# A change to a kernel

A Trainium2 kernel in raw Bass for eight cores. Each change is traced through the code before it is run; then its result is given, and at the end why.

## The inputs

From the reference program:

~~~python
kernel_name = 'mk_seq_preln_d1_jaxref_1024_a85ac7'
def setup_inputs(seed: int = 0):
    np.random.seed(seed)
    _w = jnp.asarray
    def _L0_attn_setup():
        import jax, jax.numpy as jnp
        import numpy as np
        N_HEAD = 16
        key = jax.random.key(seed)
        ks = jax.random.split(key, 5)
        B, T, C = (4, 1024, 1024)
        d = C // N_HEAD
        x = jax.random.normal(ks[0], (B, T, C), dtype=jnp.float32)
        w_attn = jax.random.normal(ks[1], (C, 3 * C), dtype=jnp.float32) * 0.02
        w_proj = jax.random.normal(ks[2], (C, C), dtype=jnp.float32) * 0.02
        embk = 0.02 * jax.random.normal(ks[3], (T, d), dtype=jnp.float32)
        embv = 0.02 * jax.random.normal(ks[4], (T, d), dtype=jnp.float32)
        return {'x': x, 'w_attn': w_attn, 'w_proj': w_proj, 'embk': embk, 'embv': embv}
    _L0_attn_in = _L0_attn_setup()
    def _L0_ffn_setup():
        import jax, jax.numpy as jnp
        import numpy as np
        B, S, D, H, E = (4, 2048, 1024, 2048, 8)
        key = jax.random.key(seed)
        ks = jax.random.split(key, 8)
        scale = 0.02
        return {'x': jax.random.normal(ks[0], (B, S, D), dtype=jnp.float32), 'Wr': jax.random.normal(ks[1], (D, E), dtype=jnp.float32) * scale, 'br': jnp.zeros((E,), dtype=jnp.float32), 'W1': jax.random.normal(ks[2], (E, D, H), dtype=jnp.float32) * scale, 'b1': jnp.zeros((E, H), dtype=jnp.float32), 'W2': jax.random.normal(ks[3], (E, H, D), dtype=jnp.float32) * scale, 'b2': jnp.zeros((E, D), dtype=jnp.float32)}
    _L0_ffn_in = _L0_ffn_setup()
    _d = {
        "L0_attn_x": _L0_attn_in["x"],
        "L0_attn_w_attn": _L0_attn_in["w_attn"],
        "L0_attn_w_proj": _L0_attn_in["w_proj"],
        "L0_attn_embk": _L0_attn_in["embk"],
        "L0_attn_embv": _L0_attn_in["embv"],
        "L0_ffn_Wr": _L0_ffn_in["Wr"],
        "L0_ffn_br": _L0_ffn_in["br"],
        "L0_ffn_W1": _L0_ffn_in["W1"],
        "L0_ffn_b1": _L0_ffn_in["b1"],
        "L0_ffn_W2": _L0_ffn_in["W2"],
        "L0_ffn_b2": _L0_ffn_in["b2"],
    }
    _x0 = _d["L0_attn_x"]
    _d["L0_attn_x"] = jax.random.normal(jax.random.fold_in(jax.random.key(seed), 1), (8, 2048, 1024), dtype=_x0.dtype)
    del _x0
    return _d
~~~

## The kernel

This version passes the check below. Parts that the changes do not touch are left out, as marked.

~~~python
import numpy as np
import ml_dtypes
import concourse.bass as bass
import concourse.mybir as mybir
from concourse.bass_utils import run_bass_kernel_spmd
from concourse.bass import AP
from contextlib import ExitStack
F32 = mybir.dt.float32
U32 = mybir.dt.uint32
I32 = mybir.dt.int32
BF16 = mybir.dt.bfloat16
AF = mybir.ActivationFunctionType
ALU = mybir.AluOpType
AXX = mybir.AxisListType.X
T = 2048
C = 1024
NT = 16
HD = 2048
NE = 8
NEGBIG = -1.0e30
NV = 256
NU = 128
ND = 1024
NK = 1152
WR = 1280
PAD = 384
NSLOT = 8
R_AHEAD = 9
Y_LAG = 8
REL = 2
NB = 15
NA = 8
XW = 1040
OUT = 1 << 20
NCONST = 14 * 16
NCROW = 8 + 7 + 64 + NB
WP = 4
FP = 16
class Ring:
    def __init__(self, size):
        self.at = {}
        self.uses = [0] * size
        self.n = 0
    def take(self, key):
        k = self.n % len(self.uses)
        self.n += 1
        self.at[key] = (k, self.uses[k])
        self.uses[k] += 1
def first_key(i):
    return max(0, (i - 8) * 128)
def chunks(n):
    return [(c, min(c + 512, n)) for c in range(0, n, 512)]
def projection_order():
    order = [("xtr", t, 0) for t in range(4)]
    for g in range(4):
        groups = [("q", g, p) for p in range(8)] + [("k", g, p) for p in range(8)] + [("v", g, s) for s in range(8)]
        for n, group in enumerate(groups):
            order.append(group)
            if g < 3 and n in (3, 8, 13, 18):
                order.append(("xtr", 4 * g + 4 + (n - 3) // 5, 0))
    return order
def distances(i):
    return min(i + 1, 8) * 128
def attention_order():
    order = [("r", v, c) for v in range(R_AHEAD) for c in range(len(chunks(distances(v // 16))))]
# ... lines 66 to 112 left out
def build():
    nc = bass.Bass("TRN2", target_bir_lowering=False)
    x_in = nc.dram_tensor("x", [T, C], F32, kind="ExternalInput").ap()
    w_attn = nc.dram_tensor("w_attn", [C, 3 * C], F32, kind="ExternalInput").ap()
    w_proj = nc.dram_tensor("w_proj", [C, C], F32, kind="ExternalInput").ap()
    ekr_in = nc.dram_tensor("ekr", [64, ND], F32, kind="ExternalInput").ap()
    evr_in = nc.dram_tensor("evr", [ND, 64], F32, kind="ExternalInput").ap()
    wr_in = nc.dram_tensor("wr", [128, 64], F32, kind="ExternalInput").ap()
    br_in = nc.dram_tensor("br", [1, NE], F32, kind="ExternalInput").ap()
    w1_in = nc.dram_tensor("w1", [NE * 128, 8 * HD], F32, kind="ExternalInput").ap()
    b1_in = nc.dram_tensor("b1", [NE * 128, 16], F32, kind="ExternalInput").ap()
    w2_in = nc.dram_tensor("w2", [NE * 128, 16 * C], F32, kind="ExternalInput").ap()
    b2_in = nc.dram_tensor("b2", [NE, C], F32, kind="ExternalInput").ap()
    eye_bf = nc.dram_tensor("eye_bf", [128, 128], BF16, kind="ExternalInput").ap()
    crow_in = nc.dram_tensor("crow", [1, NCROW], F32, kind="ExternalInput").ap()
    pcol_in = nc.dram_tensor("pcol", [128, 2], F32, kind="ExternalInput").ap()
    tokid_in = nc.dram_tensor("tokid", [128, NT], I32, kind="ExternalInput").ap()
    upper_in = nc.dram_tensor("upper", [128, 128], BF16, kind="ExternalInput").ap()
    y_out = nc.dram_tensor("y", [T, C], F32, kind="ExternalOutput").ap()
    xs_w = nc.dram_tensor("xs", [NB * 256, XW // 2], I32, kind="Internal").ap()
    xs = xs_w.bitcast(BF16)
    btab = nc.dram_tensor("btab", [40, C], BF16, kind="Internal").ap()
    x_spill = nc.dram_tensor("x_spill", [T, C], F32, kind="Internal").ap()
    rs = nc.dram_tensor("rs", [NSLOT * 2 * 128, WR], BF16, kind="Internal").ap()
    bm = nc.dram_tensor("bm", [NSLOT * 2 * 128, WR], BF16, kind="Internal").ap()
# ... lines 138 to 146 left out
        elif kind in ("q", "v", "r"):
            rbanks.take((kind, a, b))
        elif kind == "xtr":
            tbanks.take((kind, a))
        elif kind == "t":
            tbanks.take((kind, a))
            grp_no[a] = len(grp_no)
        elif kind in ("yt", "xt"):
            tbanks.take((kind, a))
        elif kind == "proj":
            for dc in range(2):
                banks.take((kind, a, dc))
        elif kind == "lg":
            banks.take((kind, a))
    bank_of = {key: (k, use) for key, (k, use) in banks.at.items()}
    bank_of.update({key: (2 + k, use) for key, (k, use) in rbanks.at.items()})
    with ExitStack() as gctx:
        E = gctx.enter_context
        def sem(name):
            return E(nc.semaphore(name))
        eye_sb = E(nc.sbuf_tensor("eye_sb", [128, 128], BF16))
        upper_sb = E(nc.sbuf_tensor("upper_sb", [128, 128], BF16))
        onesm_sb = E(nc.sbuf_tensor("onesm_sb", [128, 128], BF16))
        crow_sb = E(nc.sbuf_tensor("crow_sb", [128, NCROW], F32))
        pcol_sb = E(nc.sbuf_tensor("pcol_sb", [128, 2], F32))
        tokid_sb = E(nc.sbuf_tensor("tokid_sb", [128, NT], I32))
        br_sb = E(nc.sbuf_tensor("br_sb", [128, NE], F32))
        wr_sb = E(nc.sbuf_tensor("wr_sb", [128, 64], BF16))
        b1a_sb = E(nc.sbuf_tensor("b1a_sb", [128, NE * 16], F32))
        ekr_sb = E(nc.sbuf_tensor("ekr_sb", [128, ND], BF16))
        evf_sb = E(nc.sbuf_tensor("evf_sb", [128, 64], F32))
        st_sb = E(nc.sbuf_tensor("st_sb", [128, 64], F32))
        cst_sb = E(nc.sbuf_tensor("cst_sb", [128, 8], F32))
        mx_sb = E(nc.sbuf_tensor("mx_sb", [128, 2 * 16], F32))
        sum_sb = E(nc.sbuf_tensor("sum_sb", [128, 2 * 16], F32))
        ysc_sb = E(nc.sbuf_tensor("ysc_sb", [128, 2 * 16], F32))
        lg_sb = E(nc.sbuf_tensor("lg_sb", [128, 128], F32))
        xt_sb = E(nc.sbuf_tensor("xt_sb", [128, 2 * C], F32))
        s_const = sem("s_const")
        s_ms = sem("s_ms")
        s_fill = sem("s_fill")
        s_neg = sem("s_neg")
        s_zero = sem("s_zero")
        s_xsz = sem("s_xsz")
        s_x = [sem(f"s_x{k}") for k in range(2)]
        s_st = sem("s_st")
        s_rs = sem("s_rs")
        s_xn = sem("s_xn")
        s_wq = [sem(f"s_wq{k}") for k in range(3)]
        s_full = [sem(f"s_full{k}") for k in range(4)]
        s_free = [sem(f"s_free{k}") for k in range(4)]
        s_tfull = [sem(f"s_tfull{k}") for k in range(2)]
        s_tfree = [sem(f"s_tfree{k}") for k in range(2)]
        s_rw = [sem(f"s_rw{k}") for k in range(4)]
        s_rd = [sem(f"s_rd{k}") for k in range(3)]
        s_tab = sem("s_tab")
        s_exp = sem("s_exp")
        s_pw = [sem(f"s_pw{k}") for k in range(4)]
        s_bt = [sem(f"s_bt{k}") for k in range(3)]
        s_av = sem("s_av")
        s_ysd = sem("s_ysd")
        s_ys = sem("s_ys")
        s_wp = sem("s_wp")
        s_xq = [sem(f"s_xq{k}") for k in range(2)]
        s_spill = [sem(f"s_spill{k}") for k in range(2)]
        s_xn2 = sem("s_xn2")
        s_btab = sem("s_btab")
        s_bst = sem("s_bst")
        s_bld = sem("s_bld")
        s_rt = sem("s_rt")
        s_rexp = sem("s_rexp")
        s_rank = sem("s_rank")
        s_scat = sem("s_scat")
        s_wf = [sem(f"s_wf{k}") for k in range(4)]
        s_w1 = [sem(f"s_w1{k}") for k in range(2)]
        s_w2 = [sem(f"s_w2{k}") for k in range(2)]
        s_b1 = sem("s_b1")
        s_xr = [sem(f"s_xr{k}") for k in range(3)]
        s_xt = sem("s_xt")
        s_xb = sem("s_xb")
        s_meta = sem("s_meta")
        s_xg = [sem(f"s_xg{k}") for k in range(3)]
        s_h = sem("s_h")
        s_relu = sem("s_relu")
        s_o = sem("s_o")
        s_ev = sem("s_ev")
        s_y = [sem(f"s_y{k}") for k in range(3)]
        with ExitStack() as actx:
            A = actx.enter_context
            q_sb = A(nc.sbuf_tensor("q_sb", [128, NT * XW], BF16))
            pt_sb = A(nc.sbuf_tensor("pt_sb", [128, 3 * 1024], BF16))
            neg_sb = A(nc.sbuf_tensor("neg_sb", [128, 128], BF16))
            evr_sb = A(nc.sbuf_tensor("evr_sb", [128, 8 * 64], BF16))
            gap_sb = A(nc.sbuf_tensor("gap_sb", [128, 128], BF16))
            k_sb = A(nc.sbuf_tensor("k_sb", [128, 8 * T], BF16))
            v_sb = A(nc.sbuf_tensor("v_sb", [128, 16 * C], BF16))
            with ExitStack() as p1:
                B = p1.enter_context
                xnT = B(nc.sbuf_tensor("xnT", [128, 2 * 8 * 512], BF16))
                wqkv_sb = B(nc.sbuf_tensor("wqkv_sb", [128, 8 * 3072], BF16))
                xn_sb = B(nc.sbuf_tensor("xn_sb", [128, 2 * C], BF16))
                zero_sb = B(nc.sbuf_tensor("zero_sb", [128, WR // 2], BF16))
                fill_sb = B(nc.sbuf_tensor("fill_sb", [128, XW], BF16))
                btab_sb = B(nc.sbuf_tensor("btab_sb", [40, C], BF16))
                bt32_sb = B(nc.sbuf_tensor("bt32_sb", [40, C], F32))
            rel_sb = A(nc.sbuf_tensor("rel_sb", [128, 6 * (PAD + NK)], BF16))
            prv_sb = A(nc.sbuf_tensor("prv_sb", [128, 4 * ND], BF16))
            s_sb = A(nc.sbuf_tensor("s_sb", [128, 2 * T], F32))
            p_sb = A(nc.sbuf_tensor("p_sb", [128, 2 * 2 * T], BF16))
            bt_sb = A(nc.sbuf_tensor("bt_sb", [128, 6 * ND], BF16))
            wproj_sb = A(nc.sbuf_tensor("wproj_sb", [128, 8 * C], BF16))
            y_sb = A(nc.sbuf_tensor("y_sb", [128, C], BF16))
            yT_sb = A(nc.sbuf_tensor("yT_sb", [128, C], BF16))
            ps_s = [A(nc.psum_tensor(f"ps_s{k}", [128, 512], F32)) for k in range(4)]
            ps_t = [A(nc.psum_tensor(f"ps_t{k}", [128, 1024], BF16)) for k in range(2)]
            ps_y = [A(nc.psum_tensor(f"ps_y{k}", [128, 512], F32)) for k in range(2)]
        with ExitStack() as fctx:
            A = fctx.enter_context
            hT_sb = A(nc.sbuf_tensor("hT_sb", [128, 2 * 4096], BF16))
            xg_sb = A(nc.sbuf_tensor("xg_sb", [128, 3 * 2 * C], F32))
            w_sb = A(nc.sbuf_tensor("w_sb", [128, 2 * 32768], BF16))
            ohx_sb = A(nc.sbuf_tensor("ohx_sb", [40, NB * 128], BF16))
            bias_sb = A(nc.sbuf_tensor("bias_sb", [40, C], BF16))
            b1_sb = A(nc.sbuf_tensor("b1_sb", [128, NB * 16], F32))
            xb_sb = A(nc.sbuf_tensor("xb_sb", [128, 2 * C], BF16))
            xr_sb = A(nc.sbuf_tensor("xr_sb", [128, 3 * 2 * C], BF16))
            meta_sb = A(nc.sbuf_tensor("meta_sb", [128, NB * 4], I32))
            dp_sb = A(nc.sbuf_tensor("dp_sb", [128, 256], F32))
            oh_sb = A(nc.sbuf_tensor("oh_sb", [128, 128], BF16))
            r16_sb = A(nc.sbuf_tensor("r16_sb", [128, 5 * 16], F32))
            r8_sb = A(nc.sbuf_tensor("r8_sb", [128, 4 * 8], F32))
            cmp_sb = A(nc.sbuf_tensor("cmp_sb", [128, 8 * 23], F32))
            eb_sb = A(nc.sbuf_tensor("eb_sb", [128, 3 * NB], F32))
            pos_sb = A(nc.sbuf_tensor("pos_sb", [128, NT], U32))
            widx_sb = A(nc.sbuf_tensor("widx_sb", [128, NB], U32))
        steps = [n // 2 if n % 2 == 0 else NB - 1 - n // 2 for n in range(NB)]
        last_group = max(grp_no, key=grp_no.get)
        N_MS = 10
        N_NEG = NSLOT * 2 * 16
        q_f = q_sb[:].bitcast(F32).tensor
        q_i = q_sb[:].bitcast(I32).tensor
        def xt(i):
            return xt_sb[:, (i % 2) * C:(i % 2 + 1) * C]
        def xn(i):
            return xn_sb[:, (i % 2) * C:(i % 2 + 1) * C]
        ekr32 = v_sb[:, 0:2 * ND].bitcast(F32)
        evr32 = v_sb[:, 2 * ND:2 * ND + 1024].bitcast(F32)
        def xn2(i):
            return q_sb[:, i * XW:i * XW + C]
        def qT(v):
            i, h = divmod(v, 16)
            return q_sb[64 * (h % 2):64 * (h % 2) + 64, i * XW + h // 2 * 128:i * XW + (h // 2 + 1) * 128]
        def kT(v, a, b):
            h = v % 16
            return k_sb[64 * (h % 2):64 * (h % 2) + 64, h // 2 * T + a:h // 2 * T + b]
        def rel(v, a, b):
            o = v % 6 * (PAD + NK) + PAD
            return rel_sb[:, o + a:o + b]
        def prv(v, a, b):
            o = v % 4 * ND
            return prv_sb[:, o + a:o + b]
        def pw(v, a, b):
            o = v % 4 * T
            return p_sb[:, o + a:o + b]
        def group(key):
            v, g = key
            i = v // 16
            if g == REL:
                return bt_sb[:, v % 6 * ND:v % 6 * ND + distances(i)]
            return pw(v, g * 1024, min((g + 1) * 1024, (i + 1) * 128))
        def sums(v):
            o = v // 16 % 2 * 16 + v % 16
            return sum_sb[:, o:o + 1]
        def neg_max(v, n):
            o = v % 4 * 8 + n
            return mx_sb[:, o:o + 1]
        def key_chunks(v):
            return chunks((v // 16 + 1) * 128)
        def count(u, ring, by=16):
            return by * (u // ring + 1)
        def w1(q, k0, k1):
            return w_sb[:, q * 32768 + k0 * HD:q * 32768 + k1 * HD]
        def w2(q, m0, m1):
            return w_sb[:, q * 32768 + 16384 + m0 * C:q * 32768 + 16384 + m1 * C]
        def xb(n):
            return xb_sb[:]
        def xr(n):
            return xr_sb[:, (n % 3) * 2 * C:(n % 3 + 1) * 2 * C]
        def xbank(n, half):
            return ps_s[(10 * n + half) % 4][:].bitcast(BF16)
        def hbank(n, m):
            return ps_s[(10 * n + 2 + m // 2) % 4][:, m % 2 * 256:m % 2 * 256 + 256]
        def uses_done(eng, uses):
            n, rest = divmod(uses, 10)
            if rest <= 2:
                eng.wait_ge(s_xb, 2 * n + rest)
            else:
                eng.wait_ge(s_relu, 16 * n + 2 * (rest - 2))
        def hT(n, m):
            return hT_sb[:, (n % 2) * 4096 + m * 256:(n % 2) * 4096 + (m + 1) * 256]
        def xg(n, half):
            o = (n % 3 * 2 + half) * C
            return xg_sb[:, o:o + C]
        def meta_gate(n, half):
            o = (steps[n] * 2 + half) * 2
            return meta_sb[:, o:o + 1].bitcast(F32)
        def meta_token(n, half):
            o = (steps[n] * 2 + half) * 2
            return meta_sb[:, o + 1:o + 2].bitcast(U32)
        d_sb, pr_sb = dp_sb[:, 0:128], dp_sb[:, 128:256]
        def per_tile(t):
            return t.rearrange("p (i e) -> p i e", e=8)
        def spread_e(t16):
            return AP(t16.tensor, t16.offset, [t16.ap[0], [1, NT], [0, 8]])
        def spread_i(t8):
            return AP(t8.tensor, t8.offset, [t8.ap[0], [0, NT], [1, 8]])
        iota8 = crow_sb[:, 0:8]
        thr7 = crow_sb[:, 8:15]
        low88 = crow_sb[:, 15:79]
        bidx = crow_sb[:, 79:79 + NB]
        mx16, sum16, gate16, v16, pos16 = [r16_sb[:, k * 16:(k + 1) * 16] for k in range(5)]
        nb8, end8, s8, n8 = [r8_sb[:, k * 8:(k + 1) * 8] for k in range(4)]
        eb, same, wf = [eb_sb[:, k * NB:(k + 1) * NB] for k in range(3)]
        ps_rank = ps_y[1]
        ps_o = [ps_t[0][:].bitcast(F32), ps_t[1][:].bitcast(F32), ps_y[0][:], ps_y[1][:]]
        def bank_done(eng, key):
            k, use = bank_of[key]
            eng.wait_ge(s_free[k], use + 1)
        def bank_ready(eng, key):
            k, use = bank_of[key]
            eng.wait_ge(s_full[k], use + 1)
            return k
        def tbank_ready(eng, key):
            k, use = tbanks.at[key]
            eng.wait_ge(s_tfull[k], use + 1)
            return k
        def first_stage_over(eng):
            bank_ready(eng, ("v", 3, 7))
            eng.wait_ge(s_neg, 2 * N_NEG)
            eng.wait_ge(s_zero, N_NEG)
            eng.wait_ge(s_xsz, 16 * 2 * NB)
            eng.wait_ge(s_bst, 16)
        def sync_prog(sp):
            for t in range(NT):
                if t >= 2:
                    sp.wait_ge(s_xn, t - 1)
                sp.dma_start(out=xt(t), in_=x_in[t * 128:(t + 1) * 128, :]).then_inc(s_x[t % 2], 16)
            sp.wait_ge(s_ms, N_MS)
            for n in range(NSLOT * 2):
                sp.dma_start(out=rs[n * 128:(n + 1) * 128, 128 + ND:WR], in_=neg_sb[:]).then_inc(s_neg, 16)
                sp.dma_start(out=rs[n * 128:(n + 1) * 128, 0:128], in_=zero_sb[:, 0:128]).then_inc(s_neg, 16)
            for n in range(NSLOT * 2):
                sp.dma_start(out=bm[n * 128:(n + 1) * 128, 0:128], in_=zero_sb[:, 0:128]).then_inc(s_zero, 16)
            sp.wait_ge(s_fill, 2)
            for b in range(2 * NB):
                sp.dma_start(out=xs_w[b * 128:(b + 1) * 128, :], in_=fill_sb[:].bitcast(I32)).then_inc(s_xsz, 16)
            for kind, u, b in stage2:
                i = u // 8 if kind in ("rw", "rd", "pw", "bt") else u
                if kind in ("rw", "rd", "pw", "bt"):
                    lo, n = first_key(i), (i + 1) * 128
                    nn, nd = n - lo, distances(i)
                    slot = (u % NSLOT) * 2 * 128 * WR
                    dram_skew = [[WR - 1, 128], [128 * WR, 2], [1, nn]]
                if kind == "rw":
                    for v in (2 * u, 2 * u + 1):
                        for c in range(len(chunks(nd))):
                            bank_done(sp, ("r", v, c))
                    if u >= NSLOT:
                        sp.wait_ge(s_rd[(u - NSLOT) % 3], count(u - NSLOT, 3))
                    sp.dma_start(out=AP(rs.tensor, slot + 128 + ND - nd, [[WR, 128], [128 * WR, 2], [1, nd]]),
                                 in_=AP(prv_sb[:].tensor, (u % 2) * 2 * ND, [[4 * ND, 128], [ND, 2], [1, nd]])
                                 ).then_inc(s_rw[u % 4], 16)
                elif kind == "rd":
                    sp.wait_ge(s_rw[u % 4], count(u, 4))
                    if u == 0:
                        sp.wait_ge(s_neg, 2 * N_NEG)
                    if u >= 3:
                        for v in (2 * u - 6, 2 * u - 5):
                            bank_done(sp, ("qk", v, len(key_chunks(v)) - 1))
                    sp.dma_start(out=AP(rel_sb[:].tensor, (u % 3) * 2 * (PAD + NK) + PAD,
                                        [[6 * (PAD + NK), 128], [PAD + NK, 2], [1, nn]]),
                                 in_=AP(rs.tensor, slot + WR - 1 - nn, dram_skew)).then_inc(s_rd[u % 3], 16)
                elif kind == "pw":
                    sp.wait_ge(s_exp, 2 * u + 2)
                    if u == 0:
                        sp.wait_ge(s_zero, N_NEG)
                    if u >= NSLOT:
                        sp.wait_ge(s_bt[(u - NSLOT) % 3], count(u - NSLOT, 3))
                    sp.dma_start(out=AP(bm.tensor, slot + 128, [[WR, 128], [128 * WR, 2], [1, nn]]),
                                 in_=AP(p_sb[:].tensor, (u % 2) * 2 * T + lo, [[4 * T, 128], [T, 2], [1, nn]])
                                 ).then_inc(s_pw[u % 4], 16)
                elif kind == "bt":
                    sp.wait_ge(s_pw[u % 4], count(u, 4))
                    if u >= 3:
                        tbank_ready(sp, ("t", (2 * u - 5, REL)))
                    sp.dma_start(out=AP(bt_sb[:].tensor, (u % 3) * 2 * ND, [[6 * ND, 128], [ND, 2], [1, nd]]),
                                 in_=AP(bm.tensor, slot + 1 + nn - nd, [[WR + 1, 128], [128 * WR, 2], [1, nd]])
                                 ).then_inc(s_bt[u % 3], 16)
                elif kind == "xl":
                    if i >= 2:
# ... lines 447 to 468 left out
        def scalar_prog(act):
            act.wait_ge(s_ms, N_MS)
            def norm_scale(n):
                o = (n % 2) * 32
                act.wait_ge(s_st, 3 * (n + 1))
                act.activation(st_sb[:, o + 16:o + 17], st_sb[:, o + 14:o + 15], AF.Ln, bias=cst_sb[:, 0:1]).then_inc(s_rs, 1)
                act.wait_ge(s_rs, 2 * n + 1)
                act.activation(st_sb[:, o + 15:o + 16], st_sb[:, o + 16:o + 17], AF.Exp, bias=cst_sb[:, 2:3],
                               scale=cst_sb[:, 1:2]).then_inc(s_rs, 1)
# ... lines 478 to 534 left out
            def copy_rows(n):
                for half in range(2):
                    act.wait_ge(s_xt, 2 * n + half + 1)
                    if n >= 1:
                        act.wait_ge(s_h, 16 * n)
                    act.copy(xb(n).rearrange("p (k t) -> p k t", k=8)[:, :, half * 128:(half + 1) * 128],
                             xbank(n, half).rearrange("p (k t) -> p k t", k=8)).then_inc(s_xb, 1)
            act.wait_ge(s_b1, 2 * NE - 1)
            copy_rows(0)
            for n in range(NB):
# ... lines 545 to 551 left out
                if n + 1 < NB:
                    copy_rows(n + 1)
        def copy_group(eng, copy, key):
            n = grp_no[key]
            w = group(key).shape[1]
            k = tbank_ready(eng, ("t", key))
            if n >= 3:
                eng.wait_ge(s_av, n - 2)
            copy(pt_sb[:, (n % 3) * 1024:(n % 3) * 1024 + w], ps_t[k][:, 0:w]).then_inc(s_tfree[k], 1)
        def vector_prog(dve):
# ... lines 562 to 574 left out
            def norm_stats(n, src):
                o = (n % 2) * 32
                dve.bn_stats(st_sb[:, o:o + 6], src[:, 0:512]).then_inc(s_st, 1)
                dve.bn_stats(st_sb[:, o + 6:o + 12], src[:, 512:1024]).then_inc(s_st, 1)
                dve.wait_ge(s_st, 3 * n + 2)
                dve.bn_aggr(st_sb[:, o + 13:o + 15], st_sb[:, o:o + 12]).then_inc(s_st, 1)
            def norm_tile(t):
                o = (t % 2) * 32
                dve.wait_ge(s_x[t % 2], 16 * (t // 2 + 1))
                norm_stats(t, xt(t))
                dve.wait_ge(s_rs, 2 * t + 2)
                if t >= 2:
                    tbank_ready(dve, ("xtr", t - 2))
                dve.tensor_scalar(xn(t), xt(t), st_sb[:, o + 13:o + 14], st_sb[:, o + 15:o + 16],
                                  ALU.subtract, ALU.mult).then_inc(s_xn, 1)
# ... lines 590 to 609 left out
            for kind, u, b in stage2:
                if kind == "qk":
# ... lines 612 to 628 left out
                    dve.tensor_tensor_reduce(s_sb[:, u % 2 * T + a:u % 2 * T + e], ps_s[k][:, 0:e - a], bias, -1.0,
                                             3.0e38 if b == 0 else neg_max(u, b - 1), ALU.add, ALU.min,
                                             neg_max(u, b)).then_inc(s_free[k], 1)
                elif kind == "t" and grp_no[u] % 3 != 2:
# ... lines 633 to 666 left out
            dve.wait_ge(s_rt, 1)
            dve.tensor_reduce(mx16, per_tile(lg_sb[:]), axis=AXX, op=ALU.max).then_inc(s_rt, 1)
            dve.wait_ge(s_rt, 2)
            dve.tensor_tensor(per_tile(d_sb), per_tile(lg_sb[:]), spread_e(mx16), ALU.subtract).then_inc(s_rt, 1)
            dve.wait_ge(s_rt, 3)
            dve.scalar_tensor_tensor(per_tile(lg_sb[:]), per_tile(d_sb), 0.0, spread_i(iota8), ALU.is_ge, ALU.mult).then_inc(s_rt, 1)
            dve.wait_ge(s_rt, 4)
            dve.tensor_reduce(v16, per_tile(lg_sb[:]), axis=AXX, op=ALU.min).then_inc(s_rt, 1)
            dve.wait_ge(s_rt, 5)
            dve.tensor_tensor(per_tile(oh_sb[:]), spread_i(iota8), spread_e(v16), ALU.is_equal).then_inc(s_rt, 1)
# ... lines 677 to 748 left out
        def tensor_prog(pe):
            def bank_free(key):
                k, use = bank_of[key]
                if use > 0:
                    pe.wait_ge(s_free[k], use)
                return k
            def tbank_free(key):
                k, use = tbanks.at[key]
                if use > 0:
                    pe.wait_ge(s_tfree[k], use)
                return k
            def transposes(key, src, n):
                k = tbank_free(key)
                for cb in range(n):
                    ins = pe.transpose(ps_t[k][:, cb * 128:(cb + 1) * 128], src[:, cb * 128:(cb + 1) * 128], eye_sb[:])
                ins.then_inc(s_tfull[k], 1)
# ... lines 765 to 799 left out
                              start=True, stop=True).then_inc(s_full[k], 1)
                elif kind == "qk":
                    a, e = key_chunks(u)[b]
                    k = bank_free(("qk", u, b))
                    pe.matmul(ps_s[k][:, 0:e - a], qT(u), kT(u, a, e), start=True, stop=True).then_inc(s_full[k], 1)
                elif kind == "t":
                    v, g = u
                    if g == REL:
                        pe.wait_ge(s_bt[v // 2 % 3], count(v // 2, 3))
                    else:
                        pe.wait_ge(s_exp, v + 1)
                    transposes(("t", u), group(u), group(u).shape[1] // 128)
                elif kind == "av":
                    v, g = u
                    i, h = divmod(v, 16)
                    tk, use = tbanks.at[("t", u)]
                    pe.wait_ge(s_tfree[tk], use + 1)
                    opens = h % 8 == 0 and g == 0
                    if opens and i >= 1:
                        pe.wait_ge(s_ys, 2 * (i - 1) + h // 8 + 1)
                    o = (grp_no[u] % 3) * 1024
                    nt = group(u).shape[1] // 128
                    for j in range(nt):
                        if g == REL:
                            val = evr_sb[:, (8 - nt + j) * 64:(9 - nt + j) * 64]
                        else:
                            val = v_sb[:, (8 * g + j) * C + h * 64:(8 * g + j) * C + (h + 1) * 64]
                        ins = pe.matmul(ps_y[h // 8][:, (h % 8) * 64:(h % 8 + 1) * 64], pt_sb[:, o + j * 128:o + (j + 1) * 128],
                                        val, start=(opens and j == 0), stop=(g == REL and h % 8 == 7 and j == nt - 1),
                                        skip_group_check=True)
                    ins.then_inc(s_av, 1)
                elif kind == "yt":
                    pe.wait_ge(s_ys, 2 * u + 2)
                    transposes(("yt", u), y_sb[:], 8)
                elif kind == "proj":
                    tk, use = tbanks.at[("yt", u)]
                    pe.wait_ge(s_tfree[tk], use + 1)
                    if u == 0:
                        pe.wait_ge(s_wp, 128)
                    for dc in range(2):
                        k = bank_free(("proj", u, dc))
                        for kk in range(8):
                            ins = pe.matmul(ps_s[k][:], yT_sb[:, kk * 128:(kk + 1) * 128],
                                            wproj_sb[:, kk * C + dc * 512:kk * C + (dc + 1) * 512],
                                            start=(kk == 0), stop=(kk == 7))
                        ins.then_inc(s_full[k], 1)
                elif kind == "xt":
                    pe.wait_ge(s_xn2, u + 1)
                    transposes(("xt", u), xn2(u), 8)
                elif kind == "lg":
                    tk, use = tbanks.at[("xt", u)]
                    pe.wait_ge(s_tfree[tk], use + 1)
                    k = bank_free(("lg", u))
                    for kk in range(8):
                        ins = pe.matmul(ps_s[k][:, 0:8], yT_sb[:, kk * 128:(kk + 1) * 128], wr_sb[:, kk * 8:(kk + 1) * 8],
                                        start=(kk == 0), stop=(kk == 7))
                    ins.then_inc(s_full[k], 1)
            pe.wait_ge(s_rt, 6)
            pe.matmul(ps_rank[:, 0:128], upper_sb[:], oh_sb[:], start=True, stop=False, skip_group_check=True)
            for d in range(1, 17):
                ins = pe.matmul(ps_rank[:, d * 8:136], onesm_sb[:], oh_sb[:, 0:(17 - d) * 8],
                                start=False, stop=(d == 16), skip_group_check=True)
            ins.then_inc(s_rank, 1)
            def first_loaded(j):
                for k in range(4):
                    pe.wait_ge(s_wf[k], FP * 4 * (j + 1))
            def onehot(n):
                b = steps[n]
                return ohx_sb[:, b * 128:(b + 1) * 128]
            def second(n):
                q = n % 2
                if n < 2:
                    first_loaded(2 * n + 1)
                else:
                    pe.wait_ge(s_w2[q], 16 * WP * (n // 2))
                pe.wait_ge(s_relu, 16 * n + 16)
                for half in range(2):
                    for dc in range(2):
                        if n >= 1:
                            pe.wait_ge(s_ev, 4 * (n - 1) + 2 * half + dc + 1)
                        for m in range(16):
                            pe.matmul(ps_o[2 * half + dc], hT(n, m)[:, half * 128:(half + 1) * 128],
                                      w2(q, m, m + 1)[:, dc * 512:(dc + 1) * 512], start=(m == 0), stop=False)
                        pe.matmul(ps_o[2 * half + dc], onehot(n), bias_sb[:, dc * 512:(dc + 1) * 512],
                                  start=False, stop=True).then_inc(s_o, 1)
            pe.wait_ge(s_rt, 30)
            pe.wait_ge(s_bld, 16)
            for k in range(2):
                pe.wait_ge(s_free[k], banks.uses[k])
                pe.wait_ge(s_free[2 + k], rbanks.uses[k])
            def rows(n):
                pe.wait_ge(s_xr[n % 3], 16 * (n // 3 + 1))
                for half in range(2):
                    if 10 * n + half >= 4:
                        uses_done(pe, 10 * n + half - 3)
                    for cb in range(8):
                        ins = pe.transpose(xbank(n, half)[:, cb * 128:(cb + 1) * 128],
                                           xr(n)[:, half * C + cb * 128:half * C + (cb + 1) * 128], eye_sb[:])
                    ins.then_inc(s_xt, 1)
            rows(0)
            for n in range(NB):
                q = n % 2
                if n in (1, 2):
                    second(n - 1)
                if n < 2:
                    first_loaded(2 * n)
                else:
                    pe.wait_ge(s_w1[q], 16 * WP * (n // 2))
                pe.wait_ge(s_xb, 2 * n + 2)
                for m in range(16):
                    if m % 2 == 0 and 10 * n + m // 2 >= 2:
                        uses_done(pe, 10 * n + 2 + m // 2 - 3)
                    for kk in range(8):
                        ins = pe.matmul(hbank(n, m),
                                        w1(q, kk, kk + 1)[:, m * 128:(m + 1) * 128],
                                        xb(n)[:, kk * 256:(kk + 1) * 256], start=(kk == 0), stop=(kk == 7))
                    ins.then_inc(s_h, 1)
                if n + 1 < NB:
                    rows(n + 1)
                if n >= 3:
                    second(n - 1)
            second(NB - 1)
        def gpsimd_prog(gp):
            gp.dma_start(out=eye_sb[:], in_=eye_bf).then_inc(s_const, 16)
            gp.dma_start(out=ekr32[0:64, :], in_=ekr_in).then_inc(s_const, 16)
            gp.dma_start(out=ekr32[64:128, :], in_=ekr_in).then_inc(s_const, 16)
            for j in range(3):
                for k in range(8):
                    gp.dma_start(out=wqkv_sb[:, k * 3072 + j * C:k * 3072 + (j + 1) * C],
                                 in_=w_attn[k * 128:(k + 1) * 128, j * C:(j + 1) * C]).then_inc(s_wq[j], 16)
                if j == 0:
                    gp.dma_start(out=evr32.rearrange("p (n d) -> p n d", d=64),
                                 in_=evr_in.rearrange("(n p) d -> p n d", p=128)).then_inc(s_const, 16)
                    gp.dma_start(out=evf_sb[:], in_=AP(evr_in.tensor, 0, [[0, 128], [1, 64]])).then_inc(s_const, 16)
                    gp.dma_start(out=upper_sb[:], in_=upper_in).then_inc(s_const, 16)
                    gp.dma_start(out=crow_sb[:], in_=AP(crow_in.tensor, 0, [[0, 128], [1, NCROW]])).then_inc(s_const, 16)
                    gp.dma_start(out=pcol_sb[:], in_=pcol_in).then_inc(s_const, 16)
                    gp.dma_start(out=tokid_sb[:], in_=tokid_in).then_inc(s_const, 16)
                    gp.dma_start(out=br_sb[:], in_=AP(br_in.tensor, 0, [[0, 128], [1, NE]])).then_inc(s_const, 16)
                    gp.dma_start(out=wr_sb[:], in_=wr_in).then_inc(s_const, 16)
                    gp.dma_start(out=b1a_sb[:].rearrange("p (e m) -> p e m", m=16),
                                 in_=b1_in.rearrange("(e p) m -> p e m", p=128)).then_inc(s_const, 16)
                    for r in (0, 32):
                        gp.dma_start(out=bt32_sb[r:r + 8, :], in_=b2_in).then_inc(s_const, 16)
            gp.memset(btab_sb[:], 0.0).then_inc(s_btab, 1)
            gp.wait_ge(s_btab, 1)
            gp.wait_ge(s_const, NCONST)
            gp.tensor_copy(btab_sb[0:8, :], bt32_sb[0:8, :]).then_inc(s_btab, 1)
            gp.tensor_copy(btab_sb[32:40, :], bt32_sb[32:40, :]).then_inc(s_btab, 1)
            gp.wait_ge(s_btab, 3)
            gp.tensor_tensor(bt32_sb[32:40, :], bt32_sb[32:40, :], btab_sb[32:40, :], ALU.subtract).then_inc(s_btab, 1)
            gp.wait_ge(s_btab, 4)
            gp.tensor_copy(btab_sb[32:40, :], bt32_sb[32:40, :]).then_inc(s_btab, 1)
            gp.wait_ge(s_btab, 5)
            gp.dma_start(out=btab, in_=btab_sb[:]).then_inc(s_bst, 16)
            first_stage_over(gp)
            for k in range(8):
                gp.dma_start(out=wproj_sb[:, k * C:(k + 1) * C], in_=w_proj[k * 128:(k + 1) * 128, :]).then_inc(s_wp, 16)
            def first_weights(j, e, k0=0, k1=FP):
                w_in, cols = (w1_in, w1(j // 2, 0, 8)) if j % 2 == 0 else (w2_in, w2(j // 2, 0, 16))
                for k in range(k0, k1):
                    if j > 0 or k >= 4:
                        gp.wait_ge(s_wf[k % 4], FP * 4 * j + 16 * (k // 4))
                    w = 16384 // FP
                    gp.dma_start(out=cols[:, k * w:(k + 1) * w], in_=w_in[e * 128:(e + 1) * 128, k * w:(k + 1) * w]
                                 ).then_inc(s_wf[k % 4], 16)
            bank_ready(gp, ("qk", NV - 1, len(key_chunks(NV - 1)) - 1))
            first_weights(0, 0)
            gp.wait_ge(s_av, grp_no[NV - 1, 1] + 1)
            first_weights(1, 0)
            reg_sorted = gp.to_reg(NB * 256 - 1)
            reg_expert = gp.to_reg(NE * 128 - 1)
            reg_token = gp.to_reg(T - 1)
            gp.wait_ge(s_xsz, 16 * 2 * NB)
            gp.wait_ge(s_rt, 22)
            for i in range(NT):
                if i % 2 == 1:
                    first_weights(2, NE - 1, i // 2, i // 2 + 1)
                gp.indirect_dma_start(xs_w, bass.IndirectOffsetOnAxis(pos_sb[:, i:i + 1], 0),
                                      q_sb[:, i * XW:(i + 1) * XW].bitcast(I32), None,
                                      bounds_check=reg_sorted, oob_is_err=False).then_inc(s_scat, 16)
            def weights1(n):
                b = steps[n]
                for k in range(WP):
                    gp.indirect_dma_start(w1(n % 2, 8 // WP * k, 8 // WP * (k + 1)), None, w1_in,
                                          bass.IndirectOffsetOnAxis(widx_sb[:, b:b + 1], 0), element_offset=16384 // WP * k,
                                          bounds_check=reg_expert, oob_is_err=False).then_inc(s_w1[n % 2], 16)
            def weights2(n):
                b = steps[n]
                for k in range(WP):
                    gp.indirect_dma_start(w2(n % 2, 16 // WP * k, 16 // WP * (k + 1)), None, w2_in,
                                          bass.IndirectOffsetOnAxis(widx_sb[:, b:b + 1], 0), element_offset=16384 // WP * k,
                                          bounds_check=reg_expert, oob_is_err=False).then_inc(s_w2[n % 2], 16)
            def rows_out(n):
                for half in range(2):
                    gp.wait_ge(s_ev, 4 * n + 2 * half + 2)
                    gp.indirect_dma_start(y_out, bass.IndirectOffsetOnAxis(meta_token(n, half), 0), xg(n, half), None,
                                          bounds_check=reg_token, oob_is_err=False).then_inc(s_y[n % 3], 16)
            def residual(n):
                if n >= 3:
                    gp.wait_ge(s_y[n % 3], 32 * (n // 3))
                for half in range(2):
                    gp.indirect_dma_start(xg(n, half), None, x_spill, bass.IndirectOffsetOnAxis(meta_token(n, half), 0),
                                          bounds_check=reg_token, oob_is_err=False).then_inc(s_xg[n % 3], 16)
            first_weights(2, NE - 1, NT // 2)
            gp.wait_ge(s_scat, 16 * NT)
            for k in range(2):
                gp.wait_ge(s_spill[k], 16 * NT // 2)
            gp.wait_ge(s_meta, 16)
            residual(0)
            first_weights(3, NE - 1)
            residual(1)
            gp.wait_ge(s_rt, 29)
            for n in range(NB):
                if n >= 2:
                    residual(n)
                if n + 2 < NB:
                    gp.wait_ge(s_h, 16 * (n + 1))
                    weights1(n + 2)
                if n >= 1:
                    if n + 1 < NB:
                        gp.wait_ge(s_o, 4 * n)
                        weights2(n + 1)
                    rows_out(n - 1)
            rows_out(NB - 1)
        with nc.Block() as block:
            block.sync(sync_prog)
            block.scalar(scalar_prog)
            block.vector(vector_prog)
            block.tensor(tensor_prog)
            block.gpsimd(gpsimd_prog)
    mybir.codegen_inst_isa_subclasses(nc)
    return nc
def _host_consts():
    bf = ml_dtypes.bfloat16
    eye = np.eye(128, dtype=np.float32).astype(bf)
    crow = np.concatenate([np.arange(8) - 8, 256 * np.arange(1, 8), np.tril(np.ones((8, 8))).reshape(-1),
                           np.arange(NB)]).astype(np.float32)[None]
    pcol = np.stack([np.arange(128), np.full(128, -1)], axis=1).astype(np.float32)
    pcol[0:8, 1] = np.arange(8)
    pcol[32:40, 1] = np.arange(8)
    tokid = (np.arange(NT)[None] * 128 + np.arange(128)[:, None]).astype(np.int32)
    upper = np.triu(np.ones((128, 128), dtype=np.float32), 1).astype(bf)
    return dict(eye_bf=eye, crow=crow, pcol=pcol, tokid=tokid, upper=upper)
def by_partition(w, n):
    w = np.asarray(w, dtype=np.float32)
    return np.ascontiguousarray(w.reshape(w.shape[0], n, 128, w.shape[2]).transpose(0, 2, 1, 3).reshape(w.shape[0] * 128, -1))
_BUILD_CACHE = {}
def _get_nc():
    if "nc" not in _BUILD_CACHE:
        _BUILD_CACHE["nc"] = build()
    return _BUILD_CACHE["nc"]
def kernel(L0_attn_x, L0_attn_w_attn, L0_attn_w_proj, L0_attn_embk, L0_attn_embv,
           L0_ffn_Wr, L0_ffn_br, L0_ffn_W1, L0_ffn_b1, L0_ffn_W2, L0_ffn_b2):
    x = np.ascontiguousarray(np.asarray(L0_attn_x, dtype=np.float32))
    w_attn = np.ascontiguousarray(np.asarray(L0_attn_w_attn, dtype=np.float32))
    w_proj = np.ascontiguousarray(np.asarray(L0_attn_w_proj, dtype=np.float32))
    embk = np.asarray(L0_attn_embk, dtype=np.float32)
    embv = np.asarray(L0_attn_embv, dtype=np.float32)
    wr = by_partition(np.asarray(L0_ffn_Wr)[None], C // 128)
    br = np.ascontiguousarray(np.asarray(L0_ffn_br, dtype=np.float32).reshape(1, NE))
    w1 = by_partition(L0_ffn_W1, C // 128)
    b1 = by_partition(np.asarray(L0_ffn_b1)[:, :, None], HD // 128)
    w2 = by_partition(L0_ffn_W2, HD // 128)
    b2 = np.ascontiguousarray(np.asarray(L0_ffn_b2, dtype=np.float32))
    far_first = ND - 1 - np.arange(ND)
    ekr = np.ascontiguousarray(embk[far_first].T)
# ... lines 1067 to 1075 left out
~~~

## The check

Each version is built for the chip and then run in the instruction-level simulator with its race detector on. The run must end, and the outputs must be finite and agree with the reference within bounds. A version can fail by a data race, a semaphore race, a deadlock, NaN or inf, wrong values, a read of memory that it has not written, or a refusal by the build. The simulator fills memory that was never written with NaN and refuses most reads of bytes that still belong to an earlier tile. The race detector takes semaphore waits and drains, with what follows from them, as order. Queue order serves between TensorE's matmuls and transposes, except in the row-tile case below; on another engine it does not order a compute instruction's write after an earlier compute instruction's read, whatever the distance. It also counts as data races, when nothing orders them, two engines on one PSUM bank and 32-partition quadrant, reads included; two matmuls from different row tiles of one tiling mode into one bank and quadrant; and two Pool instructions in which different Q7 cores both read or both write the same 16 partitions, the cores being counted from each operand's start partition. A wait on an engine's compute instruction covers its earlier compute instructions. Most reads of SBUF or PSUM bytes last written under another tensor's name are refused, padding included.

## Change 1, to the kernel above

~~~diff
--- before.py
+++ after.py
@@ -218,8 +218,6 @@
         s_rank = sem("s_rank")
         s_scat = sem("s_scat")
         s_wf = [sem(f"s_wf{k}") for k in range(4)]
-        s_w1 = [sem(f"s_w1{k}") for k in range(2)]
-        s_w2 = [sem(f"s_w2{k}") for k in range(2)]
         s_b1 = sem("s_b1")
         s_xr = [sem(f"s_xr{k}") for k in range(3)]
         s_xt = sem("s_xt")
@@ -369,6 +367,12 @@
         eb, same, wf = [eb_sb[:, k * NB:(k + 1) * NB] for k in range(3)]
         ps_rank = ps_y[1]
         ps_o = [ps_t[0][:].bitcast(F32), ps_t[1][:].bitcast(F32), ps_y[0][:], ps_y[1][:]]
+        def piece_loaded(eng, j, k):
+            eng.wait_ge(s_wf[k], FP * 4 * 4 + 16 * (j + 1))
+        def layer1(n):
+            return max(0, 2 * n - 5)
+        def layer2(n):
+            return 2 * n - 2
         def bank_done(eng, key):
             k, use = bank_of[key]
             eng.wait_ge(s_free[k], use + 1)
@@ -871,7 +875,8 @@
                 if n < 2:
                     first_loaded(2 * n + 1)
                 else:
-                    pe.wait_ge(s_w2[q], 16 * WP * (n // 2))
+                    for k in range(WP):
+                        piece_loaded(pe, layer2(n), k)
                 pe.wait_ge(s_relu, 16 * n + 16)
                 for half in range(2):
                     for dc in range(2):
@@ -904,7 +909,8 @@
                 if n < 2:
                     first_loaded(2 * n)
                 else:
-                    pe.wait_ge(s_w1[q], 16 * WP * (n // 2))
+                    for k in range(WP):
+                        piece_loaded(pe, layer1(n), k)
                 pe.wait_ge(s_xb, 2 * n + 2)
                 for m in range(16):
                     if m % 2 == 0 and 10 * n + m // 2 >= 2:
@@ -978,18 +984,25 @@
                 gp.indirect_dma_start(xs_w, bass.IndirectOffsetOnAxis(pos_sb[:, i:i + 1], 0),
                                       q_sb[:, i * XW:(i + 1) * XW].bitcast(I32), None,
                                       bounds_check=reg_sorted, oob_is_err=False).then_inc(s_scat, 16)
+            def few_under_way(j, k):
+                if k >= 2:
+                    piece_loaded(gp, j, k - 2)
+                elif j >= 1:
+                    piece_loaded(gp, j - 1, k + 2)
             def weights1(n):
                 b = steps[n]
                 for k in range(WP):
+                    few_under_way(layer1(n), k)
                     gp.indirect_dma_start(w1(n % 2, 8 // WP * k, 8 // WP * (k + 1)), None, w1_in,
                                           bass.IndirectOffsetOnAxis(widx_sb[:, b:b + 1], 0), element_offset=16384 // WP * k,
-                                          bounds_check=reg_expert, oob_is_err=False).then_inc(s_w1[n % 2], 16)
+                                          bounds_check=reg_expert, oob_is_err=False).then_inc(s_wf[k], 16)
             def weights2(n):
                 b = steps[n]
                 for k in range(WP):
+                    few_under_way(layer2(n), k)
                     gp.indirect_dma_start(w2(n % 2, 16 // WP * k, 16 // WP * (k + 1)), None, w2_in,
                                           bass.IndirectOffsetOnAxis(widx_sb[:, b:b + 1], 0), element_offset=16384 // WP * k,
-                                          bounds_check=reg_expert, oob_is_err=False).then_inc(s_w2[n % 2], 16)
+                                          bounds_check=reg_expert, oob_is_err=False).then_inc(s_wf[k], 16)
             def rows_out(n):
                 for half in range(2):
                     gp.wait_ge(s_ev, 4 * n + 2 * half + 2)
~~~

### Trace

1. The hunks, in order.
 - Semaphores: `s_w1[2]` and `s_w2[2]` are removed; `s_wf[0..3]` stays.
 - New helpers: `piece_loaded` waits `s_wf[k] >= 256 + 16*(j+1)`, with `layer1(n) = max(0, 2n-5)` and `layer2(n) = 2n-2`.
 - `second(n)` for n >= 2: the `s_w2` wait becomes four `s_wf` waits.
 - PE main loop for n >= 2: the `s_w1` wait becomes four `s_wf` waits.
 - `few_under_way` is added on gpsimd, and `weights1`/`weights2` increment `s_wf[k]`, k = 0..3. No buffer, bank or shape changes.

2. Removed names. The printed users of `s_w1` and `s_w2` were the declarations, the two PE waits and the two `then_inc` calls, and all are replaced. Some lines of the sync and scalar programs are left out, so any use there is unknown. The helpers are defined before the engine programs that call them, so names resolve. No engine operand changes, so legality is unaffected.

3. Base count 256. `first_weights` runs for j = 0..3 with FP = 16 pieces each and `s_wf[k % 4]`. That is four pieces per semaphore per j, 16 each: 64 per j, 256 after j = 3. The third call is split: k = 0..7 inside the scatter loop (`i // 2` for odd i), k = 8..15 afterwards. `FP * 4 * 4` = 256 agrees.

4. Ordinals against issue order. The gpsimd loop with NB = 15 gives:
 - n=0: weights1(2), ordinal 0.
 - n=1: weights1(3), ordinal 1; weights2(2), ordinal 2.
 - n=2: weights1(4), 3; weights2(3), 4.
 - n=7: weights1(9), 13; weights2(8), 14.
 - n=12: weights1(14), 23; weights2(13), 24.
 - n=13: `n + 2 < NB` is 15 < 15, false, so no weights1; weights2(14) is ordinal 25.
 - n=14: neither.
 The formulas give layer1(2) = 0, layer1(3) = 1, layer2(2) = 2, layer1(9) = 13, layer2(8) = 14, layer1(14) = 23, layer2(13) = 24. All match. But layer2(14) = 26 while the true ordinal is 25.

5. Does the last ordinal stop the run? At `weights2(14)`, k = 0, `few_under_way(26, 0)` calls `piece_loaded(gp, 25, 2)`: `s_wf[2] >= 256 + 16*26 = 672`. Ordinals 0..24 have been issued, so `s_wf[2]` reaches at most 256 + 25*16 = 656. The only issuer of further increments is the gpsimd queue standing at that wait. If the run gets that far, it hangs on every schedule. PE would also need 256 + 16*27 = 688 on each semaphore for `second(14)`, above the final 672.

6. Steady-state semaphore reuse. Is the previous increment of `s_wf[k]` known to gpsimd before the next one is issued? For (j,0), the piece (j-1,0) was waited for at (j-1,2), by `piece_loaded(gp, j, k - 2)`. For (j,1), (j-1,1) was waited for at (j-1,3). For (j,2), (j-1,2) was waited for at (j,0), through `piece_loaded(gp, j - 1, k + 2)`. For (j,3), likewise at (j,1). So from j = 1 on, each semaphore has one piece under way at a time.

7. The handover from `first_weights(3)` to j = 0. In `first_weights(3, NE - 1)` the last four pieces, k = 12..15, wait `FP*4*3 + 16*3` = 240 on semaphores 0..3 and are then issued; their increments carry each semaphore from 240 to 256. No wait for 256 follows within `first_weights`. Next on gpsimd come `residual(1)`, `s_rt >= 29`, and at n = 0 `s_h >= 16`. Then `weights1(2)` calls `few_under_way(0, 0)`: k is not >= 2 and j is not >= 1, so no wait. The k = 0 DMA is issued with `then_inc(s_wf[0], 16)`; k = 1 the same on `s_wf[1]`.

8. Does `s_h >= 16` imply 256? That increment comes from PE's n = 0 layer. Before it PE executes `first_loaded(0)`, that is `s_wf[k] >= 64`. PE's `first_loaded(1)` (128) and `first_loaded(2)` (192) come at n = 1, and `first_loaded(3)` (256) comes in `second(1)` at n = 2. So at the issue of `weights1(2)` nothing covers 256. `s_rt >= 29` comes from the routing work; its omitted part shows no weight wait, and the printed waits for 256 occur only in `first_loaded(3)`.

9. Consequence. PE's `s_wf[0] >= 256` can be met by increments of the new k = 0 piece while piece 12 of the expert-7 second-layer weights is still missing some. The two DMAs share a queue, but the Trainium skill's DMA page says completion is not ordered that way and that two DMAs in flight on one semaphore can pass a wait early. Before the change `s_wf` took no increments after 256 and the new loads went to their own semaphores, so this wait was exact.

10. The same for k = 1 of j = 0. At k = 2 gpsimd waits `s_wf[0] >= 272`, which needs both pieces on semaphore 0. So `s_wf[0]` and `s_wf[1]` have the overlap once.

11. Destination overwrites. `weights1(2)` writes `w1(0, ..)` after `s_h >= 16`, the end of layer 1 of block 0; `weights2(2)` writes `w2(0, ..)` after `s_o >= 4`, the end of second(0). These gates are untouched, so they close the data-overwrite question.

12. Early stall check. Could the extra gpsimd waits block sooner than step 5? Each `few_under_way` for ordinals 0..24 waits for pieces already issued on the same queue, with DMAs that depend on nothing later. At n = 1, for j = 2, k = 0, the wait is (1,2), already issued. No cycle before n = 13.

13. Weighing. Two faults stand. The hang at `weights2(14)` is certain by arithmetic but lies at gpsimd iteration 13. The semaphore overlap arises at iteration 0 and follows from missing order, whatever the timing: PE's wait for 256 can be met by two different sets of increments. It is met some twelve blocks earlier, so the forecast is a semaphore race on `s_wf`, with the deadlock as second candidate.

Verdict before the run: it fails with a semaphore race (chance of passing: 2 in 100).

### Result

The version failed with a semaphore race.

~~~text
SemaphoreRace: PE (I-24042) waits for semaphore $158 s_wf0 >= 256, which can be met by Pool (I-27370) (incremented it to 208), Pool (I-27378) (incremented it to 224), Pool (I-27386) (incremented it to 240), Pool (I-27394) (incremented it to 256) and also by Pool (I-27370) (incremented it to 208), Pool (I-27378) (incremented it to 224), Pool (I-27386) (incremented it to 240), Pool (I-27405) (incremented it to 272): on hardware the wait may pass after either.
~~~

## Trying a fix

Step 9 found it: Pool I-27394 is piece 12 of `first_weights(3, NE - 1)` (256 on `s_wf0`) and I-27405 is `weights1(2)`, k = 0 (272). Gpsimd must wait for 256 on each semaphore before ordinal 0. Step 5's ordinal, 26 instead of 25, is mended too.

~~~diff
--- before.py
+++ after.py
@@ -373,5 +373,5 @@
             return max(0, 2 * n - 5)
         def layer2(n):
-            return 2 * n - 2
+            return min(2 * n - 2, 2 * NB - 5)
         def bank_done(eng, key):
             k, use = bank_of[key]
@@ -986,4 +986,6 @@
                                       bounds_check=reg_sorted, oob_is_err=False).then_inc(s_scat, 16)
             def few_under_way(j, k):
+                if j == 0:
+                    piece_loaded(gp, -1, k)
                 if k >= 2:
                     piece_loaded(gp, j, k - 2)
~~~

`piece_loaded(gp, -1, k)` waits for exactly 256 on the semaphore that the next load increments, so those increments follow all that PE's wait counts. Those pieces are already issued, so the wait cannot stall. The cap gives 24 for n = 13 and 25 for n = 14, so the last waits ask for at most 656 on gpsimd and 672 on PE, both reachable. Left-out lines that use `s_wf` remain a small risk. Chance of passing: 94 in 100.

The patched version passed the check.

The run confirms the two hunks together, in the simulator and not on a chip; neither was tested alone, so the cap in `layer2` rests on arithmetic. The patch cures the race. It gives up the overlap of the first new pieces of k = 0 and 1, each with the last earlier piece on its semaphore and, since gpsimd meets the waits in order, for k = 1 with that on the semaphore before it. "at most 656 on gpsimd" is false: `few_under_way(25, 2)` waits `s_wf[0] >= 256 + 16*26 = 672`, which ordinal 25 reaches.

## Why change 1 failed

For equal DMA increments, as here, a wait for a count is exact only if an increment that it does not count is ordered after the wait or after the increments that it does count. The Trainium skill's DMA page gives the ground: two DMAs in flight on one semaphore can pass a wait early. In the passing kernel the later loads had `s_w1` and `s_w2`.

On a chip too the wait for `s_wf[0] >= 256` in `second(1)` could pass early (not run).

The trace in hindsight. The cause was reached, and steps 7 to 9 decided it. Step 8 rested on left-out vector lines for `s_rt >= 29`, and step 2 on left-out sync and scalar lines; the result settles the first, since the race was reported. Step 5's hang recounts: ordinals 0 to 24 give 256 + 25*16 = 656, against 672 wanted at `weights2(14)`. No run showed it, since the race came first; the patched version lacks it, `min(26, 25)` being 25.

To carry over. When DMA loads are moved onto a semaphore that an earlier load phase used, check that each semaphore's first new increment is ordered after that phase's final count, as by a wait in the issuer, or after every wait of that phase that does not count it, and recount the ordinal formula at the last iteration against the pieces actually issued.
